# A change to a kernel

A Trainium2 kernel in raw Bass. Each change is traced through the code before it is run; then its result is given, and at the end why.

## The inputs

From the reference program:

~~~python
kernel_name = 'mk_dlrm_tower_d1_rec_r8_3a6445'
~~~

The reference program's inputs, by name, type and shape:

~~~text
dense_ctx: float32 [512, 16]
ids: int32 [512, 39]
tbl_0: float32 [1250, 16]
tbl_1: float32 [1250, 16]
tbl_2: float32 [12500, 16]
tbl_3: float32 [1250, 16]
tbl_4: float32 [125000, 16]
tbl_5: float32 [1250, 16]
tbl_6: float32 [1250, 16]
tbl_7: float32 [12500, 16]
tbl_8: float32 [125000, 16]
tbl_9: float32 [1250, 16]
tbl_10: float32 [125000, 16]
tbl_11: float32 [1000, 16]
tbl_12: float32 [1000, 16]
tbl_13: float32 [125000, 16]
tbl_14: float32 [1000, 16]
tbl_15: float32 [125000, 16]
tbl_16: float32 [1250, 16]
tbl_17: float32 [1250, 16]
tbl_18: float32 [1250, 16]
tbl_19: float32 [125000, 16]
tbl_20: float32 [1250, 16]
tbl_21: float32 [1250, 16]
tbl_22: float32 [12500, 16]
tbl_23: float32 [12500, 16]
tbl_24: float32 [12500, 16]
tbl_25: float32 [12500, 16]
tbl_26: float32 [125000, 16]
tbl_27: float32 [125000, 16]
tbl_28: float32 [1000, 16]
tbl_29: float32 [1000, 16]
tbl_30: float32 [1250, 16]
tbl_31: float32 [125000, 16]
tbl_32: float32 [125000, 16]
tbl_33: float32 [12500, 16]
tbl_34: float32 [1250, 16]
tbl_35: float32 [125000, 16]
tbl_36: float32 [1000, 16]
tbl_37: float32 [12500, 16]
tbl_38: float32 [1250, 16]
W_top1: float32 [272, 512]
b_top1: float32 [512]
W_top2: float32 [512, 256]
b_top2: float32 [256]
W_top3: float32 [256, 1]
L0_rec_W1: float32 [128, 39, 39]
L0_rec_b1: float32 [128]
L0_rec_W2: float32 [128, 128, 39]
L0_rec_b2: float32 [128]
~~~

## The kernel

This version passes the check below. Lines that stand in the diff are not repeated here, as marked.

~~~python
import concourse.bass as bass
from concourse import mybir
from contextlib import ExitStack
TABLES = 39
def build_tower(nc, dense_t, ids, tables, w1_fwd, w1_rev, b1, w2_t, b2, w_top1, b_top1, w_top2,
                b_top2, w_top3, y_out):
    F32, F32R, I32 = mybir.dt.float32, mybir.dt.float32r, mybir.dt.int32
    ALU = mybir.AluOpType
    ACT = mybir.ActivationFunctionType
    AX = mybir.AxisListType.X
    P = 128
    BATCH, FIELDS = ids.shape
    D = tables[0].shape[1]
    S = b1.shape[0]
    BLOCKS = BATCH // P
    TILES = 4
    STEPS_PER_BLOCK = D // TILES
# ... lines 18 to 42 stand in the diff
    DENSE = dense_t.shape[0]
    ctx = ExitStack()
    with ctx:
        def sb(name, shape, dt=F32):
            return ctx.enter_context(nc.sbuf_tensor(name, shape, dt))
        def pb(name, shape):
            return ctx.enter_context(nc.psum_tensor(name, shape, F32))
        def sem(name):
            return ctx.enter_context(nc.semaphore(name))
        ids_sb = sb("ids_sb", [P, BLOCKS * FIELDS], I32)
# ... lines 53 to 60 stand in the diff
        w1r = sb("w1r", [KR, KT, S])
        w1s = sb("w1s", [KR, KT, S])
        w2 = sb("w2", [S, FIELDS * S])
        w2_hi = sb("w2_hi", [S, FIELDS * S], F32R)
        w2_lo = sb("w2_lo", [S, FIELDS * S], F32R)
        b1c = sb("b1c", [S, 1])
        b2r = sb("b2r", [P, S])
# ... lines 68 to 77 stand in the diff
        p1_t = sb("p1_t", [S, BATCH])
        p2_n = sb("p2_n", [P, BLOCKS, S])
        p2_t = sb("p2_t", [S, BATCH])
        dense = sb("dense", [DENSE, BATCH])
        wt1 = sb("wt1", [P, 2, HID1])
        wt1_dense = sb("wt1_dense", [DENSE, HID1])
        wt2 = sb("wt2", [P, C1, HID2])
        wt3 = sb("wt3", [P, C2])
        bt1 = sb("bt1", [P, C1])
        bt2 = sb("bt2", [P, C2])
        hid1 = sb("hid1", [P, C1, BATCH])
        hid2 = sb("hid2", [P, C2, BATCH])
# ... lines 90 to 96 stand in the diff
        w2_in = sem("w2_in")
        bias_in = sem("bias_in")
        mlp_in = sem("mlp_in")
        ones_set = sem("ones_set")
        ident_set = sem("ident_set")
        ids_staged = sem("ids_staged")
        rows_in = sem("rows_in")
        x0_ready = sem("x0_ready")
# ... lines 105 to 113 stand in the diff
        lo_done = sem("lo_done")
        p1_done = sem("p1_done")
        ya_full = sem("ya_full")
        yv_full = sem("yv_full")
        prod_done = sem("prod_done")
        added = sem("added")
        macs = sem("macs")
# ... lines 121 to 126 stand in the diff
        p2t_set = sem("p2t_set")
        h1_full = sem("h1_full")
        h1_set = sem("h1_set")
        h2_full = sem("h2_full")
        h2_set = sem("h2_set")
        y_full = sem("y_full")
        y_set = sem("y_set")
        y_stored = sem("y_stored")
        def x0_scalar(i, q, m):
            return x0[:, bass.ds(i * STEP_X0 + (m * TILES + q), 1)]
        def w2_cols(w, g, n):
            return w[:, GM * g * S:(GM * g + n) * S]
        block = ctx.enter_context(nc.Block())
        @block.sync
# ... lines 141 to 147 stand in the diff
                             src[0:full, :].rearrange("(t p) s -> p t s", p=KR)).then_inc(w1_in, 16)
# ... lines 149 to 154 stand in the diff
            sp.dma_start(wt2[:], w_top2.rearrange("(k p) n -> p k n", p=P)).then_inc(mlp_in, 16)
# ... lines 156 to 161 stand in the diff
        @block.gpsimd
        def _(pool):
            def stage_ids(blk):
                nc.gpsimd.tensor_copy(ids_blk[:], ids_sb[:, bass.ds(blk * FIELDS, FIELDS)]).then_inc(ids_staged, 1)
                pool.wait_ge(ids_staged, blk + 1)
            def gather(fields):
                for f in fields:
                    nc.gpsimd.indirect_dma_start(
                        out=rows[:, f * D:(f + 1) * D], out_offset=None, in_=tables[f],
# ... lines 171 to 198 stand in the diff
                    pool.wait_ge(x0_ready, (blk + 1) * STEPS_PER_BLOCK)
                    stage_ids(blk + 1)
                for k in range(STEPS_PER_BLOCK):
                    for q in range(TILES):
                        add_tile(blk * STEPS_PER_BLOCK + k, q)
                        if gathers and k < GATHER_STEPS:
                            f = (k * TILES + q) * per_tile
                            gather(range(min(f, FIELDS), min(f + per_tile, FIELDS)))
                    if gathers and k == GATHER_STEPS - 1:
                        spread_x0(blk + 1)
            pool.wait_ge(ids_in, 16)
            stage_ids(0)
            gather(range(FIELDS))
            nc.gpsimd.memset(ones[:], 1.0).then_inc(ones_set, 1)
            pool.wait_ge(ones_set, 1)
            nc.gpsimd.affine_select(out=ident[:], in_=ones[:], compare_op=ALU.is_equal, fill=0.0, base=0,
                                    pattern=[[-1, P]], channel_multiplier=1).then_inc(ident_set, 1)
            spread_x0(0)
            block_of_steps(0, True)
# ... lines 218 to 264 stand in the diff
                out = bank[:, 0:n * S]
                hi, lo = x1_hi[:, q * P:(q + 1) * P], x1_lo[:, q * P:(q + 1) * P]
                nc.tensor.matmul(out, hi, w2_cols(w2_hi, g, n), start=True, stop=False)
                nc.tensor.matmul(out, hi, w2_cols(w2_lo, g, n), start=False, stop=False)
                nc.tensor.matmul(out, lo, w2_cols(w2_hi, g, n), start=False, stop=True).then_inc(full, 1)
            def step(i, last):
                for q in range(TILES):
                    if q == 0:
                        pe.wait_ge(lo_done, i * 2 + 1)
                    if q == TILES - 1:
# ... lines 275 to 290 stand in the diff
            with nc.tensor.Fori(1, STEPS - 1) as i:
                step(i, False)
            step(STEPS - 1, True)
# ... lines 294 to 327 stand in the diff
                    act.wait_ge(lo_done, i * 2)
                    act.wait_ge(p1_done, i)
                nc.scalar.activation(x1[:], x1_ps[:], ACT.Relu, bias=b1c[:, 0:1]).then_inc(x1_done, 1)
            def split_hi(i, part):
                cols = slice(0, NS - P) if part == 0 else slice(NS - P, NS)
                act.wait_ge(x1_done, i + 1)
                if not (isinstance(i, int) and i == 0):
                    act.wait_ge(ya_full, i * (TILES * NA) - (NA if part == 0 else 0))
                nc.scalar.copy(x1_hi[:, cols], x1[:, cols]).then_inc(hi_done, 1)
            def products(i, q, k):
# ... lines 338 to 373 stand in the diff
            step(0, False)
            with nc.scalar.Fori(1, STEPS - 1) as i:
# ... lines 376 to 405 stand in the diff
                nc.vector.tensor_tensor(x1_lo[:, cols], x1[:, cols], x1_hi[:, cols], ALU.subtract).then_inc(lo_done, 1)
            def sum_x1(i):
                dve.wait_ge(x1_done, i + 1)
                nc.vector.tensor_reduce(p1[:, bass.ds(i * P, P)], x1[:].rearrange("s (q b) -> s b q", b=P),
                                        AX, ALU.add).then_inc(p1_done, 1)
            def mac_group(i, q, k):
                g, n = V_GROUPS[k]
                tile = i * TILES + q
# ... lines 414 to 420 stand in the diff
                    if op == 0:
                        nc.vector.scalar_tensor_tensor(out=half, in0=y, scalar=x, in1=b2r[:], op0=ALU.mult,
                                                       op1=ALU.add).then_inc(macs, 1)
                    elif op == 1:
                        nc.vector.tensor_scalar(half, y, x, None, ALU.mult).then_inc(macs, 1)
                    else:
                        dve.wait_ge(macs, tile * V_OPS + (op - 1))
                        nc.vector.scalar_tensor_tensor(out=half, in0=y, scalar=x, in1=half, op0=ALU.mult,
# ... lines 429 to 451 stand in the diff
                    else:
                        dve.wait_ge(p2_done, tile)
                        nc.vector.scalar_tensor_tensor(out=out, in0=total[:], scalar=0.0, in1=out, op0=ALU.max,
# ... lines 455 to 472 stand in the diff
            dve.wait_ge(w1_in, 16 * 4)
            nc.vector.tensor_tensor(w1s[:, 0:KT - 1, :], w1f[:, 0:KT - 1, :], w1r[:, 0:KT - 1, :],
                                    ALU.add).then_inc(w1_fold, 1)
            dve.wait_ge(w1_fold, 1)
            nc.vector.tensor_copy(w1s[0:FIELDS, 0, :], w1f[0:FIELDS, 0, :])
            nc.vector.tensor_tensor(w1s[0:k_rows[-1], KT - 1, :], w1f[0:k_rows[-1], KT - 1, :],
                                    w1r[0:k_rows[-1], KT - 1, :], ALU.add).then_inc(w1_fold, 1)
# ... lines 480 to 494 stand in the diff
                                    p1[:].rearrange("s (k j b) -> s k b j", k=BLOCKS, b=P),
                                    AX, ALU.add).then_inc(p_sums, 1)
            dve.wait_ge(p2_done, STEPS * TILES)
            nc.vector.tensor_reduce(p2_n[:], p2[:].rearrange("p (k j s) -> p k s j", k=BLOCKS, s=S),
                                    AX, ALU.add).then_inc(p_sums, 1)
def kernel(**inputs):
    import numpy as np
    import concourse.bacc as bacc
    from concourse import mybir as mb
    from concourse.bass_utils import run_bass_kernel_spmd
    fields = TABLES
    shifts = (fields + 1) // 2
    m = np.tile(np.arange(fields), shifts)
    far = (m + np.repeat(np.arange(shifts), fields)) % fields
    w1 = np.asarray(inputs["L0_rec_W1"])
    def columns(a):
        return np.asarray(a).reshape(-1, 128).T
    arrays = {
        "dense_t": np.asarray(inputs["dense_ctx"]).T,
        "ids": inputs["ids"],
        **{f"tbl_{f}": inputs[f"tbl_{f}"] for f in range(fields)},
        "w1_fwd": w1[:, m, far].T,
        "w1_rev": w1[:, far, m].T,
        "b1": inputs["L0_rec_b1"],
        "w2_t": np.asarray(inputs["L0_rec_W2"]).transpose(1, 2, 0).reshape(128, -1),
        "b2": inputs["L0_rec_b2"],
        "w_top1": inputs["W_top1"], "b_top1": columns(inputs["b_top1"]),
        "w_top2": inputs["W_top2"], "b_top2": columns(inputs["b_top2"]),
        "w_top3": columns(inputs["W_top3"]),
    }
    arrays = {k: np.ascontiguousarray(a) for k, a in arrays.items()}
    batch = arrays["ids"].shape[0]
    nc = bacc.Bacc("TRN2", target_bir_lowering=False, num_devices=1)
    aps = {k: nc.dram_tensor(k, a.shape, mb.dt.from_np(a.dtype), kind="ExternalInput").ap() for k, a in arrays.items()}
    tables = [aps.pop(f"tbl_{f}") for f in range(fields)]
    y_out = nc.dram_tensor("y_out", (batch, 1), mb.dt.float32, kind="ExternalOutput").ap()
    build_tower(nc, tables=tables, y_out=y_out, **aps)
    result = run_bass_kernel_spmd(nc, [arrays], core_ids=[0])
    return result.results[0]["y_out"]
~~~

## The check

Each version is built for the chip and then run in the instruction-level simulator with its race detector on. The run must end, and the outputs must be finite and agree with the reference within bounds. A version can fail by a data race, a semaphore race, a deadlock, NaN or inf, wrong values, a read of memory that it has not written, or a refusal by the build. The simulator fills memory that was never written with NaN and refuses most reads of bytes that still belong to an earlier tile.

## Change 1, to the kernel above

~~~diff
--- before.py
+++ after.py
@@ -18,25 +18,34 @@
     STEPS = BLOCKS * STEPS_PER_BLOCK
     SHIFTS = (FIELDS + 1) // 2
     PAIRS = FIELDS * SHIFTS
-    KT = -(-PAIRS // P)
-    KR = 112
+    KS = P // FIELDS
+    KR = KS * FIELDS
+    KT = -(-SHIFTS // KS)
     k_rows = [min(KR, PAIRS - KR * t) for t in range(KT)]
     WIDE = FIELDS + SHIFTS - 1
-    STEP_X0 = WIDE * TILES
-    FD = FIELDS * TILES
+    STEP_X0 = FIELDS * TILES
     NS = TILES * P
+    PAIR = 2
     GM = 4
-    groups = [(g, min(GM, FIELDS - GM * g)) for g in range(-(-FIELDS // GM))]
-    NG = len(groups)
-    V_GROUPS, A_GROUPS = groups[0::2], groups[1::2]
+    KINDS = "AVAVAAVAAV"
+    NG = len(KINDS)
+    groups = [(g, min(GM, FIELDS - GM * g)) for g in range(NG)]
+    V_GROUPS = [x for x in groups if KINDS[x[0]] == "V"]
+    A_GROUPS = [x for x in groups if KINDS[x[0]] == "A"]
     NV, NA = len(V_GROUPS), len(A_GROUPS)
     V_OPS = sum(n for _, n in V_GROUPS)
-    ADDS = NA - 1
-    V_RING, A_RING = 2, 4
-    PROD_RING = 4
-    assert (TILES * NV) % V_RING == 0 and (TILES * NA) % A_RING == 0 and (TILES * NA) % PROD_RING == 0
-    Z_CHUNKS = 5
-    ZS = SHIFTS // Z_CHUNKS
+    ADDS = NA - 2
+    V_RING, A_RING = 4, 3
+    assert (TILES * NV) % V_RING == 0 and (TILES * NA) % A_RING == 0
+    assert GM * NG >= FIELDS and all(n == GM for _, n in A_GROUPS)
+    T_AT = 1
+    X0T_AT = 3
+    PAIRS_AT = [17 + 2 * t for t in range(KT)]
+    L1_AT = [19 + 2 * t for t in range(KT)]
+    RELU_AT = L1_AT[-1] + 2
+    LO_AT = RELU_AT + 2
+    P1_AT = 11
+    FINISH_AT = [1, 3, 4, 6, 8]
     GATHER_STEPS = 3
     HID1, HID2 = w_top1.shape[1], w_top2.shape[1]
     C1, C2 = HID1 // P, HID2 // P
@@ -53,8 +62,12 @@
         ids_blk = sb("ids_blk", [P, FIELDS], I32)
         rows = sb("rows", [P, FIELDS * D])
         x0 = sb("x0", [P, STEPS * STEP_X0])
-        pairs = sb("pairs", [P, PAIRS * TILES])
-        pairs_t = sb("pairs_t", [KR, KT, NS])
+        x0_step = sb("x0_step", [P, STEP_X0])
+        x0_t = sb("x0_t", [PAIR * FIELDS, TILES // PAIR, P])
+        scratch = nc.dram_tensor("x0_scratch", (WIDE, NS), F32, kind="Internal").ap()
+        near = sb("near", [KR, NS])
+        far = sb("far", [KR, KT, NS])
+        pairs = sb("pairs", [KR, KT, NS])
         ident = sb("ident", [P, P])
         ones = sb("ones", [P, P])
         w1f = sb("w1f", [KR, KT, S])
@@ -68,10 +81,10 @@
         x1 = sb("x1", [S, NS])
         x1_hi = sb("x1_hi", [S, NS], F32R)
         x1_lo = sb("x1_lo", [S, NS], F32R)
-        prod = sb("prod", [P, PROD_RING, GM * S])
+        prod = sb("prod", [P, NA, GM * S])
         psum_g = sb("psum_g", [P, 2, GM * S])
         acc = sb("acc", [P, 2, 2 * S])
-        fold = sb("fold", [P, 2 * S])
+        fold = sb("fold", [P, GM * S])
         total = sb("total", [P, S])
         p1 = sb("p1", [S, STEPS * P])
         p2 = sb("p2", [P, STEPS * S])
@@ -90,7 +103,6 @@
         y_sb = sb("y_sb", [1, BATCH])
         yv = [pb(f"yv{i}", [P, GM * S]) for i in range(V_RING)]
         ya = [pb(f"ya{i}", [P, GM * S]) for i in range(A_RING)]
-        pt = pb("pt", [P, NS])
         x1_ps = pb("x1_ps", [P, NS])
         ids_in = sem("ids_in")
         w1_in = sem("w1_in")
@@ -105,9 +117,12 @@
         w1_fold = sem("w1_fold")
         w2_hi_set = sem("w2_hi_set")
         w2_lo_set = sem("w2_lo_set")
+        x0_staged = sem("x0_staged")
+        x0t_full = sem("x0t_full")
+        x0t_set = sem("x0t_set")
+        scratch_in = sem("scratch_in")
+        factors_in = sem("factors_in")
         pairs_done = sem("pairs_done")
-        pt_full = sem("pt_full")
-        pt_read = sem("pt_read")
         l1_done = sem("l1_done")
         x1_done = sem("x1_done")
         hi_done = sem("hi_done")
@@ -121,6 +136,7 @@
         fold_a = sem("fold_a")
         fold_b = sem("fold_b")
         fold_c = sem("fold_c")
+        fold_d = sem("fold_d")
         p2_done = sem("p2_done")
         p_sums = sem("p_sums")
         p2t_full = sem("p2t_full")
@@ -141,7 +157,6 @@
         def _(sp):
             sp.dma_start(ids_sb[:].rearrange("p (k f) -> p k f", f=FIELDS),
                          ids.rearrange("(k p) f -> p k f", p=P)).then_inc(ids_in, 16)
-            sp.dma_start(w2[:], w2_t).then_inc(w2_in, 16)
             full = KR * (KT - 1)
             for dst, src in ((w1f, w1_fwd), (w1r, w1_rev)):
                 sp.dma_start(dst[:, 0:KT - 1, :],
@@ -149,6 +164,7 @@
                 sp.dma_start(dst[0:k_rows[-1], KT - 1, :], src[full:PAIRS, :]).then_inc(w1_in, 16)
             sp.dma_start(b1c[:], b1.rearrange("(s a) -> s a", a=1)).then_inc(bias_in, 16)
             sp.dma_start(b2r[:], b2.partition_broadcast(P)).then_inc(bias_in, 16)
+            sp.dma_start(w2[:], w2_t).then_inc(w2_in, 16)
             sp.dma_start(dense[:], dense_t).then_inc(mlp_in, 16)
             sp.dma_start(wt1[:], w_top1[0:2 * P, :].rearrange("(k p) n -> p k n", p=P)).then_inc(mlp_in, 16)
             sp.dma_start(wt1_dense[:], w_top1[2 * P:2 * P + DENSE, :]).then_inc(mlp_in, 16)
@@ -156,6 +172,23 @@
             sp.dma_start(wt3[:], w_top3).then_inc(mlp_in, 16)
             sp.dma_start(bt1[:], b_top1).then_inc(mlp_in, 16)
             sp.dma_start(bt2[:], b_top2).then_inc(mlp_in, 16)
+            def spread_factors(i):
+                sp.wait_ge(x0t_set, i + 1)
+                for r in range(PAIR):
+                    to = scratch.rearrange("f (j r b) -> f j r b", r=PAIR, b=P)[:, :, r, :]
+                    of = x0_t[r * FIELDS:(r + 1) * FIELDS]
+                    sp.dma_start(to[0:FIELDS], of).then_inc(scratch_in, 16)
+                    sp.dma_start(to[FIELDS:WIDE], of[0:WIDE - FIELDS]).then_inc(scratch_in, 16)
+                sp.wait_ge(scratch_in, (i + 1) * (32 * PAIR))
+                for j in range(KS):
+                    part = slice(j * FIELDS, (j + 1) * FIELDS)
+                    n = len(range(j, SHIFTS, KS))
+                    src = bass.AP(scratch.tensor, j * NS, [[NS, FIELDS], [KS * NS, n], [1, NS]])
+                    sp.dma_start(near[part, :], scratch[0:FIELDS, :]).then_inc(factors_in, 16)
+                    sp.dma_start(far[part, 0:n, :], src).then_inc(factors_in, 16)
+            spread_factors(0)
+            with nc.sync.Fori(1, STEPS) as i:
+                spread_factors(i)
             sp.wait_ge(y_set, 1)
             sp.dma_start(y_out.rearrange("b a -> a b"), y_sb[:]).then_inc(y_stored, 16)
             sp.wait_ge(y_stored, 16)
@@ -171,28 +204,24 @@
                         in_offset=bass.IndirectOffsetOnAxis(ap=ids_blk[:, f:f + 1], axis=0)).then_inc(rows_in, 16)
             def spread_x0(blk):
                 pool.wait_ge(rows_in, (blk + 1) * (16 * FIELDS))
-                src = rows[:].rearrange("p (f k t) -> p k f t", k=STEPS_PER_BLOCK, t=TILES)
                 n = STEPS_PER_BLOCK * STEP_X0
-                dst = x0[:, bass.ds(blk * n, n)].rearrange("p (k f t) -> p k f t", k=STEPS_PER_BLOCK, t=TILES)
-                for k in range(STEPS_PER_BLOCK):
-                    nc.gpsimd.tensor_copy(dst[:, k, 0:FIELDS], src[:, k])
-                    last = nc.gpsimd.tensor_copy(dst[:, k, FIELDS:WIDE], src[:, k, 0:WIDE - FIELDS])
-                last.then_inc(x0_ready, STEPS_PER_BLOCK)
+                nc.gpsimd.tensor_copy(
+                    x0[:, bass.ds(blk * n, n)].rearrange("p (k f t) -> p k f t", k=STEPS_PER_BLOCK, t=TILES),
+                    rows[:].rearrange("p (f k t) -> p k f t", k=STEPS_PER_BLOCK, t=TILES)
+                ).then_inc(x0_ready, STEPS_PER_BLOCK)
             def add_tile(i, q):
                 tile = i * TILES + q
+                out = psum_g[:, q % 2, :]
                 for j in range(ADDS):
-                    n = A_GROUPS[j + 1][1] * S
-                    slot = (q * NA + j + 1) % PROD_RING
-                    out = psum_g[:, q % 2, 0:n]
                     pool.wait_ge(prod_done, tile * NA + (j + 2))
                     if j == 0:
                         if not (isinstance(i, int) and i == 0 and q < 2):
                             pool.wait_ge(fold_a, tile - 1)
-                        before = prod[:, (q * NA) % PROD_RING, 0:n]
+                        before = prod[:, 0, :]
                     else:
                         pool.wait_ge(added, tile * ADDS + j)
                         before = out
-                    nc.gpsimd.tensor_tensor(out, before, prod[:, slot, 0:n], ALU.add).then_inc(added, 1)
+                    nc.gpsimd.tensor_tensor(out, before, prod[:, j + 1, :], ALU.add).then_inc(added, 1)
             def block_of_steps(blk, gathers):
                 per_tile = -(-FIELDS // (GATHER_STEPS * TILES))
                 if gathers:
@@ -218,47 +247,37 @@
             with nc.gpsimd.Fori(1, BLOCKS - 1) as blk:
                 block_of_steps(blk, True)
             block_of_steps(BLOCKS - 1, False)
-        def pt_at(t):
-            return 2 * t + 1
-        def l1_at(t):
-            return 2 * t + 4
-        def next_step_work(q, g):
-            pos = (q - 1) * NG + g
-            if q in (1, 2):
-                return [("pt", t) for t in range(KT) if pt_at(t) == pos] + \
-                       [("l1", t) for t in range(KT) if l1_at(t) == pos]
-            return []
         @block.tensor
         def _(pe):
-            def transpose_pairs(i, t):
-                pe.wait_ge(pairs_done, (i + 1) * Z_CHUNKS)
-                if not (isinstance(i, int) and i == 0 and t == 0):
-                    pe.wait_ge(pt_read, i * KT + t)
+            def transpose_x0(i):
+                pe.wait_ge(x0_staged, i + 1)
+                if not (isinstance(i, int) and i == 0):
+                    pe.wait_ge(x1_done, i)
+                n = PAIR * FIELDS
+                for j in range(TILES // PAIR):
+                    last = nc.tensor.transpose(x1_ps[0:n, j * P:(j + 1) * P], x0_step[:, j * n:(j + 1) * n], ident[:])
+                last.then_inc(x0t_full, 1)
+            def layer1(i, t):
+                pe.wait_ge(pairs_done, i * KT + (t + 1))
+                if t == 0:
+                    pe.wait_ge(x0t_set, i + 1)
                 n = k_rows[t]
-                src = pairs[:].rearrange("p (k t) -> p t k", t=TILES)
-                for q in range(TILES):
-                    last = nc.tensor.transpose(pt[0:n, q * P:(q + 1) * P], src[:, q, KR * t:KR * t + n], ident[:])
-                last.then_inc(pt_full, 1)
-            def layer1(i, t):
-                pe.wait_ge(pt_read, i * KT + (t + 1))
-                if t == 0 and not (isinstance(i, int) and i == 0):
-                    pe.wait_ge(x1_done, i)
-                n = k_rows[t]
-                last = nc.tensor.matmul(x1_ps[:], w1s[0:n, t, :], pairs_t[0:n, t, :],
+                last = nc.tensor.matmul(x1_ps[:], w1s[0:n, t, :], pairs[0:n, t, :],
                                         start=(t == 0), stop=(t == KT - 1))
                 if t == KT - 1:
                     last.then_inc(l1_done, 1)
             def layer2(i, q, g, n):
                 tile = i * TILES + q
-                k = g // 2
                 static = isinstance(i, int)
-                if g % 2 == 0:
+                if KINDS[g] == "V":
+                    k = V_GROUPS.index((g, n))
                     if not (static and tile * NV + k < V_RING):
                         back = k - V_RING
                         done = sum(m for _, m in V_GROUPS[:back % NV + 1]) + (back // NV) * V_OPS
                         pe.wait_ge(macs, tile * V_OPS + done)
                     bank, full = yv[(q * NV + k) % V_RING], yv_full
                 else:
+                    k = A_GROUPS.index((g, n))
                     if not (static and tile * NA + k < A_RING):
                         pe.wait_ge(prod_done, tile * NA + (k - A_RING + 1))
                     bank, full = ya[(q * NA + k) % A_RING], ya_full
@@ -275,16 +294,16 @@
                         pe.wait_ge(lo_done, i * 2 + 2)
                     for g, n in groups:
                         layer2(i, q, g, n)
-                        for kind, t in ([] if last else next_step_work(q, g)):
-                            (transpose_pairs if kind == "pt" else layer1)(i + 1, t)
+                        at = q * NG + g
+                        if not last and at == T_AT:
+                            transpose_x0(i + 1)
+                        if not last and at in L1_AT:
+                            layer1(i + 1, L1_AT.index(at))
             pe.wait_ge(ident_set, 1)
+            transpose_x0(0)
+            pe.wait_ge(w1_fold, 2)
             for t in range(KT):
-                transpose_pairs(0, t)
-                if t == 0:
-                    pe.wait_ge(w1_fold, 2)
-                if t > 0:
-                    layer1(0, t - 1)
-            layer1(0, KT - 1)
+                layer1(0, t)
             pe.wait_ge(w2_hi_set, 1)
             pe.wait_ge(w2_lo_set, 1)
             step(0, False)
@@ -294,34 +313,41 @@
             pe.wait_ge(mlp_in, 16 * 7)
             pe.wait_ge(p_sums, 2)
             for k in range(BLOCKS):
-                last = nc.tensor.transpose(pt[:, k * P:(k + 1) * P], p2_n[:, k, :], ident[:])
+                last = nc.tensor.transpose(x1_ps[:, k * P:(k + 1) * P], p2_n[:, k, :], ident[:])
             last.then_inc(p2t_full, 1)
             for c in range(C1):
                 cols = slice(c * P, (c + 1) * P)
-                nc.tensor.matmul(ya[c][:], wt1[:, 0, cols], p1_t[:], start=True, stop=False)
-                nc.tensor.matmul(ya[c][:], wt1_dense[:, cols], dense[:], start=False, stop=False)
+                nc.tensor.matmul(yv[c][:], wt1[:, 0, cols], p1_t[:], start=True, stop=False)
+                nc.tensor.matmul(yv[c][:], wt1_dense[:, cols], dense[:], start=False, stop=False)
                 pe.wait_ge(p2t_set, 1)
-                nc.tensor.matmul(ya[c][:], wt1[:, 1, cols], p2_t[:], start=False, stop=True).then_inc(h1_full, 1)
+                nc.tensor.matmul(yv[c][:], wt1[:, 1, cols], p2_t[:], start=False, stop=True).then_inc(h1_full, 1)
             for k in range(C1):
                 pe.wait_ge(h1_set, k + 1)
                 for c in range(C2):
-                    last = nc.tensor.matmul(yv[c][:], wt2[:, k, c * P:(c + 1) * P], hid1[:, k, :],
+                    last = nc.tensor.matmul(ya[c][:], wt2[:, k, c * P:(c + 1) * P], hid1[:, k, :],
                                             start=(k == 0), stop=(k == C1 - 1))
                     if k == C1 - 1:
                         last.then_inc(h2_full, 1)
             for k in range(C2):
                 pe.wait_ge(h2_set, k + 1)
-                last = nc.tensor.matmul(x1_ps[0:1, :], wt3[:, k:k + 1], hid2[:, k, :],
+                last = nc.tensor.matmul(ya[C2][0:1, :], wt3[:, k:k + 1], hid2[:, k, :],
                                         start=(k == 0), stop=(k == C2 - 1))
             last.then_inc(y_full, 1)
         @block.scalar
         def _(act):
-            def copy_pairs(i, t):
-                act.wait_ge(pt_full, i * KT + (t + 1))
-                if t == 0 and not (isinstance(i, int) and i == 0):
-                    act.wait_ge(l1_done, i)
-                n = k_rows[t]
-                nc.scalar.copy(pairs_t[0:n, t, :], pt[0:n, :]).then_inc(pt_read, 1)
+            def stage_x0(i):
+                act.wait_ge(x0_ready, i + 1)
+                if not (isinstance(i, int) and i == 0):
+                    act.wait_ge(x0t_full, i)
+                nc.scalar.copy(x0_step[:].rearrange("p (t f) -> p f t", t=TILES),
+                               x0[:, bass.ds(i * STEP_X0, STEP_X0)].rearrange("p (f t) -> p f t", t=TILES)
+                               ).then_inc(x0_staged, 1)
+            def copy_x0t(i):
+                act.wait_ge(x0t_full, i + 1)
+                if not (isinstance(i, int) and i == 0):
+                    act.wait_ge(scratch_in, i * (32 * PAIR))
+                    act.wait_ge(pairs_done, i * KT)
+                nc.scalar.copy(x0_t[:].rearrange("p j b -> p (j b)"), x1_ps[0:PAIR * FIELDS, 0:TILES // PAIR * P]).then_inc(x0t_set, 1)
             def relu_x1(i):
                 act.wait_ge(l1_done, i + 1)
                 if not (isinstance(i, int) and i == 0):
@@ -338,36 +364,36 @@
                 g, n = A_GROUPS[k]
                 tile = i * TILES + q
                 act.wait_ge(ya_full, tile * NA + (k + 1))
-                if not (isinstance(i, int) and tile * NA + k < PROD_RING):
-                    back = k - PROD_RING
-                    act.wait_ge(added, tile * ADDS + ((back // NA) * ADDS + max(back % NA, 1)))
+                if not (isinstance(i, int) and tile == 0):
+                    if k <= ADDS:
+                        act.wait_ge(added, (tile - 1) * ADDS + max(k, 1))
+                    else:
+                        act.wait_ge(fold_a, tile)
                 bank = ya[(q * NA + k) % A_RING]
-                slot = (q * NA + k) % PROD_RING
                 for j in range(n):
-                    last = nc.scalar.activation(prod[:, slot, j * S:(j + 1) * S], bank[:, j * S:(j + 1) * S],
+                    last = nc.scalar.activation(prod[:, k, j * S:(j + 1) * S], bank[:, j * S:(j + 1) * S],
                                                 ACT.Copy, scale=x0_scalar(i, q, GM * g + j))
                 last.then_inc(prod_done, 1)
             def step(i, last):
-                act.wait_ge(x0_ready, i + 1)
+                if not last:
+                    stage_x0(i + 1)
                 for q in range(TILES):
-                    for g, _n in groups:
-                        if g % 2:
-                            products(i, q, g // 2)
-                        if not last:
-                            for kind, t in next_step_work(q, g):
-                                if kind == "pt":
-                                    copy_pairs(i + 1, t)
-                            if (q, g) == (2, 7):
-                                relu_x1(i + 1)
-                            if (q, g) == (3, 1):
-                                split_hi(i + 1, 0)
-                            if (q, g) == (3, NG - 1):
-                                split_hi(i + 1, 1)
+                    for g, n in groups:
+                        if KINDS[g] == "A":
+                            products(i, q, A_GROUPS.index((g, n)))
+                        at = q * NG + g
+                        if not last and at == X0T_AT:
+                            copy_x0t(i + 1)
+                        if not last and at == RELU_AT:
+                            relu_x1(i + 1)
+                            split_hi(i + 1, 0)
+                if not last:
+                    split_hi(i + 1, 1)
+            stage_x0(0)
+            copy_x0t(0)
             act.wait_ge(w2_in, 16)
             nc.scalar.copy(w2_hi[:], w2[:]).then_inc(w2_hi_set, 1)
             act.wait_ge(bias_in, 32)
-            for t in range(KT):
-                copy_pairs(0, t)
             relu_x1(0)
             split_hi(0, 0)
             split_hi(0, 1)
@@ -376,30 +402,26 @@
                 step(i, False)
             step(STEPS - 1, True)
             act.wait_ge(p2t_full, 1)
-            nc.scalar.copy(p2_t[:], pt[:]).then_inc(p2t_set, 1)
+            nc.scalar.copy(p2_t[:], x1_ps[:]).then_inc(p2t_set, 1)
             act.wait_ge(mlp_in, 16 * 7)
             for c in range(C1):
                 act.wait_ge(h1_full, c + 1)
-                nc.scalar.activation(hid1[:, c, :], ya[c][:], ACT.Relu, bias=bt1[:, c:c + 1]).then_inc(h1_set, 1)
+                nc.scalar.activation(hid1[:, c, :], yv[c][:], ACT.Relu, bias=bt1[:, c:c + 1]).then_inc(h1_set, 1)
             for c in range(C2):
                 act.wait_ge(h2_full, c + 1)
-                nc.scalar.activation(hid2[:, c, :], yv[c][:], ACT.Relu, bias=bt2[:, c:c + 1]).then_inc(h2_set, 1)
+                nc.scalar.activation(hid2[:, c, :], ya[c][:], ACT.Relu, bias=bt2[:, c:c + 1]).then_inc(h2_set, 1)
             act.wait_ge(y_full, 1)
-            nc.scalar.copy(y_sb[:], x1_ps[0:1, :]).then_inc(y_set, 1)
+            nc.scalar.copy(y_sb[:], ya[C2][0:1, :]).then_inc(y_set, 1)
         @block.vector
         def _(dve):
-            def multiply_pairs(i, c):
-                if c == 0:
-                    dve.wait_ge(x0_ready, i + 1)
+            def multiply_pairs(i, t):
+                if t == 0:
+                    dve.wait_ge(factors_in, i * (32 * KS) + 32 * KS)
                     if not (isinstance(i, int) and i == 0):
-                        dve.wait_ge(pt_full, i * KT)
-                near = x0[:, bass.ds(i * STEP_X0, FD)]
-                far = x0[:, bass.ds(i * STEP_X0 + c * ZS * TILES, FD)]
-                part = list(near.ap[0])
-                near = bass.AP(near.tensor, near.offset, [part, [0, ZS], [1, FD]])
-                far = bass.AP(far.tensor, far.offset, [part, [TILES, ZS], [1, FD]])
-                out = pairs[:, c * ZS * FD:(c + 1) * ZS * FD].rearrange("p (z f) -> p z f", z=ZS)
-                nc.vector.tensor_tensor(out, near, far, ALU.mult).then_inc(pairs_done, 1)
+                        dve.wait_ge(l1_done, i)
+                n = k_rows[t]
+                nc.vector.tensor_tensor(pairs[0:n, t, :], near[0:n, :], far[0:n, t, :],
+                                        ALU.mult).then_inc(pairs_done, 1)
             def split_lo(i, part):
                 cols = slice(0, NS - P) if part == 0 else slice(NS - P, NS)
                 dve.wait_ge(hi_done, i * 2 + (part + 1))
@@ -414,7 +436,7 @@
                 dve.wait_ge(yv_full, tile * NV + (k + 1))
                 bank = yv[(q * NV + k) % V_RING]
                 for j in range(n):
-                    op = GM * k + j
+                    op = sum(m for _, m in V_GROUPS[:k]) + j
                     half = acc[:, q % 2, (op % 2) * S:(op % 2 + 1) * S]
                     y = bank[:, j * S:(j + 1) * S]
                     x = x0_scalar(i, q, GM * g + j)
@@ -429,23 +451,27 @@
                                                        op1=ALU.add).then_inc(macs, 1)
             def finish_tile(i, q, part):
                 tile = i * TILES + q
+                begun = isinstance(i, int) and tile == 0
                 if part == 0:
                     dve.wait_ge(added, (tile + 1) * ADDS)
-                    if not (isinstance(i, int) and tile == 0):
-                        dve.wait_ge(fold_c, tile)
-                    g = psum_g[:, q % 2, :]
-                    nc.vector.tensor_tensor(fold[:], g[:, 0:2 * S], g[:, 2 * S:4 * S], ALU.add).then_inc(fold_a, 1)
+                    dve.wait_ge(prod_done, (tile + 1) * NA)
+                    if not begun:
+                        dve.wait_ge(fold_d, tile)
+                    nc.vector.tensor_tensor(fold[:], psum_g[:, q % 2, :], prod[:, NA - 1, :], ALU.add).then_inc(fold_a, 1)
                 if part == 1:
                     dve.wait_ge(fold_a, tile + 1)
-                    dve.wait_ge(macs, (tile + 1) * V_OPS)
-                    nc.vector.tensor_tensor(fold[:], fold[:], acc[:, q % 2, :], ALU.add).then_inc(fold_b, 1)
+                    nc.vector.tensor_tensor(fold[:, 0:2 * S], fold[:, 0:2 * S], fold[:, 2 * S:4 * S], ALU.add).then_inc(fold_b, 1)
                 if part == 2:
                     dve.wait_ge(fold_b, tile + 1)
-                    if not (isinstance(i, int) and tile == 0):
-                        dve.wait_ge(p2_done, tile)
-                    nc.vector.tensor_tensor(total[:], fold[:, 0:S], fold[:, S:2 * S], ALU.add).then_inc(fold_c, 1)
+                    dve.wait_ge(macs, (tile + 1) * V_OPS)
+                    nc.vector.tensor_tensor(fold[:, 0:2 * S], fold[:, 0:2 * S], acc[:, q % 2, :], ALU.add).then_inc(fold_c, 1)
                 if part == 3:
                     dve.wait_ge(fold_c, tile + 1)
+                    if not begun:
+                        dve.wait_ge(p2_done, tile)
+                    nc.vector.tensor_tensor(total[:], fold[:, 0:S], fold[:, S:2 * S], ALU.add).then_inc(fold_d, 1)
+                if part == 4:
+                    dve.wait_ge(fold_d, tile + 1)
                     out = p2[:, bass.ds(i * S, S)]
                     if q == 0:
                         nc.vector.tensor_scalar(out, total[:], 0.0, None, ALU.max).then_inc(p2_done, 1)
@@ -455,18 +481,21 @@
                                                        op1=ALU.add).then_inc(p2_done, 1)
             def step(i, first, last):
                 for q in range(TILES):
-                    for k in range(NV):
-                        mac_group(i, q, k)
-                        if k >= 1:
+                    for g, n in groups:
+                        if KINDS[g] == "V":
+                            mac_group(i, q, V_GROUPS.index((g, n)))
+                        at = q * NG + g
+                        if g in FINISH_AT:
+                            part = FINISH_AT.index(g)
                             if q > 0:
-                                finish_tile(i, q - 1, k - 1)
+                                finish_tile(i, q - 1, part)
                             elif not first:
-                                finish_tile(i - 1, TILES - 1, k - 1)
-                        if q == 0 and not last:
-                            multiply_pairs(i + 1, k)
-                        if (q, k) == (1, 0):
+                                finish_tile(i - 1, TILES - 1, part)
+                        if at == P1_AT:
                             sum_x1(i)
-                        if (q, k) == (3, 1) and not last:
+                        if not last and at in PAIRS_AT:
+                            multiply_pairs(i + 1, PAIRS_AT.index(at))
+                        if not last and at == LO_AT:
                             split_lo(i + 1, 0)
                 if not last:
                     split_lo(i + 1, 1)
@@ -480,15 +509,15 @@
             dve.wait_ge(w2_hi_set, 1)
             nc.vector.tensor_tensor(w2_lo[:], w2[:], w2_hi[:], ALU.subtract).then_inc(w2_lo_set, 1)
             dve.wait_ge(bias_in, 32)
-            for c in range(Z_CHUNKS):
-                multiply_pairs(0, c)
+            for t in range(KT):
+                multiply_pairs(0, t)
             split_lo(0, 0)
             split_lo(0, 1)
             step(0, True, False)
             with nc.vector.Fori(1, STEPS - 1) as i:
                 step(i, False, False)
             step(STEPS - 1, False, True)
-            for part in range(4):
+            for part in range(len(FINISH_AT)):
                 finish_tile(STEPS - 1, TILES - 1, part)
             dve.wait_ge(p1_done, STEPS)
             nc.vector.tensor_reduce(p1_t[:].rearrange("s (k b) -> s k b", b=P),
~~~

### Trace

1. The diff, in order.
   - Constants: KR becomes a multiple of FIELDS, there are new KINDS groups and rings, and new `*_AT` positions.
   - Buffers: `x0_step`, `x0_t`, DRAM `scratch`, `near`, `far`, `pairs` (pair rows on partitions), `prod` with NA slots, a wider `fold`. Bank `pt` goes.
   - Semaphores: `x0_staged`, `x0t_full`, `x0t_set`, `scratch_in`, `factors_in`, `fold_d` come; `pt_full`, `pt_read` go.
   - Sync: `w2` load moved; `spread_factors` added.
   - Pool: one spread copy; `add_tile` uses fixed slots.
   - PE: `transpose_x0` and `layer1` share `x1_ps`; bank choice by KINDS; the tail uses `yv`, `ya[C2]` and `x1_ps`.
   - ACT: `stage_x0`, `copy_x0t`, new prod waits, new positions for relu and `split_hi`.
   - DVE: `multiply_pairs` by tile, `finish_tile` in five parts, new positions.

2. Numbers. FIELDS=39 and SHIFTS=20 give KS=3, KR=117, KT=7, PAIRS=780, with last k_rows 780-702=78. WIDE=58. A groups are g=0,2,4,5,7,8 (NA=6, all of size 4). V groups are g=1,3,6,9 (NV=4, V_OPS=15). ADDS=4. 16%4=0 and 24%3=0, so the assertions hold. PSUM is 4+3+1=8 banks, as 2+4+2 before. L1_AT is 19..31, RELU_AT 33, LO_AT 35, PAIRS_AT 17..29, all inside 0..39.

3. Do the factors land in the right rows? `x0_step` is (t f), so transpose j yields rows r*39+f for t=2j+r. `to[..., r, :]` takes the same t. Far source row is j+m+3t. For j=1, t=6, m=38 it is 57, the last scratch row. For j=2, n=6, so partitions 78..116 of tile 6 are unwritten, but `far[0:n, t, :]` with n=78 never reads them. The weight rows are shift*39+m, which agrees.

4. Is buffer reuse ordered? Per step `scratch_in` rises 4*16=64 and `factors_in` 6*16=96, matching `32 * PAIR` and `32 * KS`. `copy_x0t(i)` waits `scratch_in` i*64 and `pairs_done` i*7 before releasing Sync by `x0t_set`, so near, far and scratch are all consumed before overwrite: those multiplies had waited for every factor DMA. The scratch read waits for the full write count, which the Trainium skill (DMA page) gives as the sign that data has landed. `pairs` rewrites wait `l1_done` i. This closes.

5. `x1_ps` sharing: `transpose_x0(i+1)` waits `x1_done` i+1, past relu i. `layer1` at t=0 waits `x0t_set`, past the ACT read. `stage_x0` waits `x0t_full` i before rewriting `x0_step`. DVE lost its direct `x0_ready` wait, but `factors_in` descends from `x0t_set`, `x0t_full`, `x0_staged` and so `x0_ready`. Ordered.

6. Rings. V: back=k-4, so the wait is macs of the same group one tile earlier; for tile 5, k=3 it is 75+15-15=75, right for bank 3. A: tile 5, k=0 is use 30, bank 0, waiting prod_done 28, so use 27 is finished. Slots 0..4 of prod wait the matching add of the previous tile; slot 5 waits `fold_a` tile, its only reader. `psum_g` j=0 waits `fold_a` tile-1, the reader two tiles back. No collision.

7. DVE folds: part 0 waits `added` and `prod_done`, then adds all 512 columns. Parts 1 to 3 each wait the prior part, and part 0 waits `fold_d`. `acc` is now read in part 2 instead of part 1. Could the next tile of that parity overwrite it? Part 3 waits `fold_c` at g=6 of the intervening tile, before that overwrite. `op` is 0,4,8,12 at group starts, so `op - 1` waits remain sound.

8. Deadlock? ACT product k=5 of tile t needs part 0 of tile t-1, which DVE runs after its g=1 of t. PE reaches that once `prod_done` 6t-2 is met, well behind ACT. Pool spreads the next block at k=2, ahead of ACT's early staging at the last step of a block. No cycle appears.

9. Tail: `p_sums` 2 follows every `p2_done`, hence all macs and products, before PE reuses yv and ya. The old indices bounded C1 by 4 and C2 by 2, so `yv[c]` and `ya[C2]` exist.

10. Who still reads x1_hi when ACT rewrites it? `split_hi` is unchanged: `act.wait_ge(ya_full, i * (TILES * NA) - (NA if part == 0 else 0))`. It counts only A banks. In the old split, groups[1::2] made g=9 an A group, so the last A group of a tile was also its last reader. KINDS now ends in V: g=8 is the last A, and g=9 still reads `hi` after it.

11. Part 0, target step 1: the wait is ya_full ≥ 24-6=18, met by tile 2's g=8, while tile 2's g=9 reads x1_hi columns 256:384. Is that open? At position 33 ACT has already run products for tile 3, g=0 and g=2, which waited ya_full 19 and 20. Those matmuls come after tile 2's g=9 on PE, and the TensorE page says MATMULs complete in program order. Closed.

12. Part 1, target step 1: after tile 3 ACT calls `split_hi(i + 1, 1)` and waits ya_full ≥ 24. Tile 3's g=8 supplies the 24th. PE then issues g=9: two matmuls with `hi` = x1_hi[:, 384:512] and one with `lo`, incrementing `yv_full`, which ACT never waits on. ACT's g=8 products waited only on ya_full 24 and `fold_a` 3, the latter about tile 2. x1_done 2 comes from ACT itself at position 33. No increment after g=9 reaches ACT before `nc.scalar.copy(x1_hi[:, cols], ...)` on columns 384:512. So the ACT write and the PE read of the same SBUF bytes are unordered, on every step but the last.

13. Does `split_lo` part 1 share it? DVE consumes g=9 through `yv_full` before reaching it, so x1_lo is safe. Only x1_hi is exposed.

14. Space: far and pairs roughly replace pairs and pairs_t; x0 shrinks by 304 bytes per step; prod grows 4 KiB. Growth is small. New operands start at partition 0 for compute engines; partitions 39 and 78 appear only in DMAs. Nothing suggests a refusal.

15. Weighing: factors, rings and folds hold. The missing order between tile 3's g=9 matmuls and the part 1 hi copy is structural and arises first between step 0 and step 1. Stale or new operands might also spoil values, but the race detector should report the unordered pair first.

Verdict before the run: it fails with a data race (chance of passing: 4 in 100).

### Result

The version failed with a data race.

~~~text
RaceCondition: Single-core race (core 0)
WRITE(x1_hi) without proper synchronization with prior op READ(x1_hi) which is PE instruction #137, but this WRITE is only synchronized with PE instructions through #135.
Prior Instruction I-1609 :  PE Matmult out=[dt.float32@yv3_set:[[512, 128], [1, 384]]] in=[dt.float32r@w2_lo_set+4608:[[4992, 128], [1, 384]], dt.float32r@x1_hi_set+384:[[512, 128], [1, 128]]] start_tensor_calc=False stop_tensor_calc=False tile_size=(128, 128) tile_position=(0, 0) 
Current Instruction I-2282 : ACT TensorCopy wait:S[ya_full]>=24 out=[dt.float32r@x1_hi_set+384:[[512, 128], [1, 128]]] in=[dt.float32@x1_set+384:[[512, 128], [1, 128]]]  update:S[hi_done]++1
~~~

## Trying a fix

Step 12 found this: part 1 of `split_hi` writes x1_hi from column 384 on `ya_full` >= 24, while g=9's matmul into yv3 (PE #137) still reads it; the wait covers PE only through #135. The repair must count `yv_full`, which the last reader increments.

~~~diff
--- before.py
+++ after.py
@@ -359,5 +359,5 @@
                 act.wait_ge(x1_done, i + 1)
                 if not (isinstance(i, int) and i == 0):
-                    act.wait_ge(ya_full, i * (TILES * NA) - (NA if part == 0 else 0))
+                    act.wait_ge(yv_full, i * (TILES * NV) - (NV if part == 0 else 0))
                 nc.scalar.copy(x1_hi[:, cols], x1[:, cols]).then_inc(hi_done, 1)
             def products(i, q, k):
~~~

For target step 1 the waits become `yv_full` >= 12 and 16, the g=9 increments of tiles 2 and 3. Each follows every matmul on the columns about to be rewritten, A groups included. The new risk is a cycle: tile 3's g=9 needs only tile 2's macs and splits of the current step, so none of it waits on part 1. A second fault hidden behind the first remains possible, but the other rings and folds recount cleanly. Chance of passing: 88 in 100.

The patched version passed the check.

The run confirms that the exchanged wait ends the race and that no other fault shows; the patched version was not run on a chip. It cures the fault and gives up the unsafe overlap. Part 0 was already ordered, and its half was not tested alone. "The repair must count `yv_full`" is too strict: a wait for DVE's `macs` of that group, which follow `yv_full`, would order the copy too. "needs only tile 2's macs and splits of the current step" is too narrow: g=9 also stands behind `prod_done` and `pairs_done` waits in PE's queue.

## Why change 1 failed

The deciding rule comes from the code and the message: an overwrite by another engine must be ordered after the last reader, either by the wait that guards it or by another wait, as part 0 is by the products' waits of step 11. Part 1 has neither. In the passing kernel `groups[1::2]` made g=9 the last A group, so the `ya_full` wait covered it. The Trainium skill's TensorE page has MATMULs complete in program order, so one increment on g=9's last matmul covers the earlier reads. The skill's architecture page calls unsynced concurrent access a real hazard, so a chip is exposed too.

The trace in hindsight. The forecast of a data race was right. Step 12 decided it, and step 10 had named the changed premise. The `yv3` of the message is the bank that g=9 of tile 3 takes, which step 12 did not name.

Recounted and holding: 24-6=18 for part 0 in step 11, closed by `ya_full` 19 and 20 at position 33; 64 and 96 for the two DMA counters in step 4; 75 for the V ring and 28 for the A ring in step 6; 304 bytes per step for x0 in step 14.

The patched version differs from the failing one in this wait alone, so its pass supports the closures of steps 3 to 9 and 14 under the check. It settles nothing about the chip.

To carry over. When work groups are redistributed between engines with separate completion semaphores, find which group now reads a shared operand last, and check that the overwrite is ordered after that group, by a wait on its semaphore or by another wait that already follows it.
